# A change to a kernel

A Trainium2 kernel in raw Bass. Each change is traced through the code before it is run; then its result is given, and at the end why.

## The inputs

From the reference program:

~~~python
kernel_name = 'mk_gps_d2_gnn_r16_280b8b'
~~~

The reference program's inputs, by name, type and shape:

~~~text
x: float32 [3125, 256]
src: int32 [50000]
dst: int32 [50000]
edge_type_8: int32 [50000]
L0_gnn_W: float32 [8, 256, 256]
L0_gnn_attn_src: float32 [8, 32]
L0_gnn_attn_dst: float32 [8, 32]
L0_mix_W_qkv: float32 [256, 384]
L0_mix_W_out: float32 [128, 256]
L0_mix_b_out: float32 [256]
L0_ffn_Wr: float32 [256, 8]
L0_ffn_W1s: float32 [256, 1024]
L0_ffn_b1s: float32 [1024]
L0_ffn_W2s: float32 [1024, 256]
L0_ffn_b2s: float32 [256]
L0_ffn_W1p: float32 [8, 256, 1024]
L0_ffn_b1p: float32 [8, 1024]
L0_ffn_W2p: float32 [8, 1024, 256]
L0_ffn_b2p: float32 [8, 256]
L1_gnn_W1: float32 [256, 256]
L1_gnn_b1: float32 [256]
L1_gnn_W2: float32 [256, 256]
L1_gnn_att_src: float32 [256]
L1_gnn_att_dst: float32 [256]
L1_gnn_b2: float32 [256]
L1_mix_w_qkv: float32 [256, 768]
L1_mix_b_qkv: float32 [768]
L1_mix_norm_g: float32 [256]
L1_mix_norm_b: float32 [256]
L1_mix_w_fc1: float32 [256, 768]
L1_mix_b_fc1: float32 [768]
L1_mix_w_fc2: float32 [768, 256]
L1_mix_b_fc2: float32 [256]
L1_ffn_attention_mask: float32 [8, 1, 1, 256]
L1_ffn_wr: float32 [256, 1]
L1_ffn_br: float32 [1]
L1_ffn_w1: float32 [256, 1024]
L1_ffn_b1: float32 [1024]
L1_ffn_w2: float32 [1024, 256]
L1_ffn_b2: float32 [256]
~~~

## The kernel

This version passes the check below. Parts that the changes do not touch are left out, as marked.

~~~python
import itertools
from contextlib import ExitStack, contextmanager
import concourse.bass as bass
from concourse import mybir
ALU = mybir.AluOpType
ACT = mybir.ActivationFunctionType
AX = mybir.AxisListType
F32 = mybir.dt.float32
I32 = mybir.dt.int32
BF16 = mybir.dt.bfloat16
P = 128
N = 3125
D = 256
DC = D // P
NT = (N + P - 1) // P
NP = NT * P
TAIL = N - (NT - 1) * P
U = 5
# ... lines 19 to 21 left out
CH = 16
# ... lines 23 to 25 left out
def before(u, slots, unroll=U):
# ... lines 27 to 30 left out
def earlier(i, u, slots, unroll=U):
# ... lines 32 to 66 left out
    def sb(self, name, shape, dt=F32):
        return self.ctx.enter_context(self.nc.sbuf_tensor(name, shape, dt))
    def ps(self, name, shape, dt=F32):
        return self.ctx.enter_context(self.nc.psum_tensor(name, shape, dt))
# ... lines 71 to 76 left out
        of = slice(lo, lo + many)
# ... lines 78 to 87 left out
        of = slice(lo, lo + many)
# ... lines 89 to 98 left out
        def _(pool):
            pool.iota(c.iota[:], [[1, P]], 0, 0, allow_small_or_imprecise_dtypes=True)
            pool.iota(part[:], [[0, 1]], 0, 1, allow_small_or_imprecise_dtypes=True)
            pool.iota(c.head[:], [[P, DC], [-D0, H0]], 0, 1, allow_small_or_imprecise_dtypes=True)
            pool.iota(c.token[:], [[P, NT]], 0, 1, allow_small_or_imprecise_dtypes=True).then_inc(iotas, 1)
        @block.sync
        def _(sp):
            full = (NT - 1) * P
            sp.dma_start(x[:, 0:NT - 1, :], x_in[0:full].rearrange("(t p) d -> p t d", p=P)).then_inc(x_loaded, 16)
            sp.wait_ge(x_zeroed, 1)
            sp.dma_start(x[0:TAIL, NT - 1, :], x_in[full:N]).then_inc(x_loaded, 16)
            sp.wait_ge(x_loaded, 32)
# ... lines 111 to 136 left out
        self.ident = m.sb("ident", [P, P])
        self.slide = m.sb("slide", [P, 2 * CH + P, H0], BF16)
def layer_norm(nc, tag, c, x, xnt, xn=None, gain=None, bias=None):
# ... lines 140 to 146 left out
        turn = m.ps(tag + "turn", [P, U, 512])
# ... lines 148 to 225 left out
        turn = m.ps("turn0", [P, 2, 512])
        score = m.ps("score0", [P, DC, R0, 2 * H0])
        @block.sync
        def _(sp):
            sp.dma_start(w[:], a["L0_gnn_W"].rearrange("r o f -> (r o) f").rearrange("(q p) f -> p q f", p=P)).then_inc(w_loaded, 16)
            for s, n in enumerate(("attn_src", "attn_dst")):
                sp.dma_start(av[:, s, :], a["L0_gnn_" + n].rearrange("h d -> (h d)").rearrange("(k p) -> p k", p=P),
                             allow_slow_non_contiguous=True).then_inc(av_loaded, 16)
            sp.dma_start(cat[:, :, CK:CS], a["L0_mix_W_qkv"].rearrange("(k p) j -> p k j", p=P)[:, :, P:3 * P]).then_inc(kv_loaded, 16)
            sp.wait_ge(kv_loaded, 16)
        @block.vector
        def _(dve):
            dve.wait_ge(av_loaded, 32)
            for k in range(DC):
                for s in range(2):
                    dve.tensor_scalar(heads[:, k, s, :], c.head32[:, k, :], av[:, s, k:k + 1], None,
                                      ALU.mult).then_inc(blocked, 1)
# ... lines 243 to 273 left out
NB = (E + BLK - 1) // BLK
G = NB + NT - 1
# ... lines 276 to 289 left out
        self.last = m.sb("e_last", [BH, 2, BLK])
# ... lines 291 to 319 left out
        def _(dve):
            dve.memset(raw[:, 1, 1, :], FAR)
            dve.memset(raw[:, 0, 1, :], 0)
            dve.memset(raw[:, 2, 1, :], 0).then_inc(zeroed, 1)
# ... lines 324 to 329 left out
        def _(sp):
            sp.wait_ge(packed_up, 1)
            for h in range(2):
                sp.dma_start(packed[h * BH:(h + 1) * BH], pk[:, h, :]).then_inc(stored, 16)
            sp.wait_ge(stored, 32)
# ... lines 335 to 352 left out
        def _(pe):
            pe.matmul(total[:, 0:NT + 1], c.ones[0:BH, :], cnt[:], start=True, stop=True).then_inc(totalled, 1)
            for q, src in enumerate((rawf[:, 0], vrow)):
                for h in range(2):
                    for k in range(K2):
                        last = pe.transpose(turn[:, q, (h * K2 + k) * P:(h * K2 + k) * P + BH],
                                            src[:, h, k * P:(k + 1) * P], c.ident[0:BH, 0:BH])
                last.then_inc(block_turned, 1)
        @block.scalar
        def _(act):
            for q, dst in enumerate((e.block_src, e.block_row)):
                act.wait_ge(block_turned, q + 1)
                act.copy(dst[:].rearrange("p k (h b) -> p k h b", h=2),
                         turn[:, q, :].rearrange("p (h k b) -> p k h b", h=2, k=K2)[:, :, :, 0:BH]).then_inc(block_kept, 1)
# ... lines 367 to 587 left out
SLOPE = 0.2
PARTS = 3
def several(nc, engine, row, lo, many, top, waited=False):
# ... lines 591 to 593 left out
def split(dve, chain, base, src, parts, rest):
    dve.tensor_copy(parts(0), src).then_inc(chain, 1)
    for i in range(1, PARTS):
        dve.wait_ge(chain, base + 2 * i - 1)
        dve.tensor_tensor(rest, src if i == 1 else rest, parts(i - 1), ALU.subtract).then_inc(chain, 1)
        dve.wait_ge(chain, base + 2 * i)
        dve.tensor_copy(parts(i), rest).then_inc(chain, 1)
    dve.wait_ge(chain, base + 2 * PARTS - 1)
# ... lines 602 to 616 left out
        landed, stored = (landed0, landed1, landed2), (stored0, stored1, stored2)
# ... lines 618 to 621 left out
        of = m.sb("p_of", [P, 2, K2, U, H0 * R0])
        pick = m.sb("p_pick", [P, K2, U * H0 * R0])
        wq = m.sb("p_wq", [P, DC, P])
        wqt = m.sb("p_wqt", [P, DC, P])
# ... lines 626 to 634 left out
        ring = m.ps("p_ring", [P, 4, 512])
# ... lines 636 to 646 left out
        def _(pool):
            pool.wait_ge(preset, 1)
            for v in range(UNITS):
                if v >= 2:
                    pool.wait_ge(picked, v - 1)
                pool.tensor_tensor(of[:, v % 2], rid[:].rearrange("p h r -> p (h r)").unsqueeze(1).unsqueeze(1).broadcast_to([P, K2, U, H0 * R0]),
                                   e.rel[:, :, v * U:(v + 1) * U].unsqueeze(3).broadcast_to([P, K2, U, H0 * R0]), ALU.subtract).then_inc(masked, 1)
# ... lines 654 to 795 left out
        self.block, self.multiplied, self.kept = names
        self.xnt, self.w, self.mask, self.ring = xnt, w, mask, ring
        self.keys, self.vals, self.sc_src, self.sc = keys, vals, sc_src, sc
    def tiles(self, lo, hi):
        multiplied, kept, ring = self.multiplied, self.kept, self.ring
        @self.block.tensor
        def _(pe):
            for t in range(lo, hi):
                if t >= 2:
                    pe.wait_ge(kept, t - 1)
                for k in range(DC):
                    last = pe.matmul(ring[:, t % 2, 0:WIDE], self.xnt[:, k, t * P:(t + 1) * P], self.w[:, k, :], start=(k == 0), stop=(k == DC - 1))
                last.then_inc(multiplied, 1)
        @self.block.scalar
        def _(act):
            for t in range(lo, hi):
                act.wait_ge(multiplied, t + 1)
                act.activation(self.keys[:, t, :], ring[:, t % 2, 0:P], ACT.Identity, bias=self.mask[:, t:t + 1])
                act.copy(self.vals[:, t, :], ring[:, t % 2, P:2 * P])
                act.copy(self.sc_src[:, t, :], ring[:, t % 2, 2 * P:2 * P + R0 * H0])
                act.copy(self.sc[:, t, :], ring[:, t % 2, 2 * P + R0 * H0:WIDE]).then_inc(kept, 1)
# ... lines 817 to 847 left out
        turn, small = banks[:, 0:2, :], banks[:, 2, :]
# ... lines 849 to 946 left out
SLOTS = 14
LAG = 5
# ... lines 949 to 957 left out
        gathered = others[0:slots]
# ... lines 959 to 965 left out
        def _(pool):
            for b in range(NB):
                if b >= slots:
                    pool.wait_ge(freed, b - slots + 1)
                for k in range(K2):
                    pool.indirect_dma_start(rows[:, b % slots, k, :], None, table,
                                            bass.IndirectOffsetOnAxis(index[:, k, b:b + 1], 0)).then_inc(gathered[b % slots], 16)
# ... lines 973 to 1060 left out
        self.xnt_rows, self.x_rows, self.act_func, self.weights = xnt_rows, x_rows, act_func, weights
        self.fb = weights[2].shape[1]
        steps = []
        for lo in range(0, NT, 2):
# ... lines 1065 to 1070 left out
        self.up, self.shaped, self.down, self.biased, self.added = sems[0:5]
        self.turned, self.rows, self.parked = sems[5:8], sems[8:12], sems[12:16]
# ... lines 1073 to 1100 left out
        for lo, many, f, t in self.due[n]:
# ... lines 1102 to 1124 left out
        for lo, many, f, t in self.due[n]:
# ... lines 1126 to 1134 left out
        for lo, many, f, t in self.due[n - 4] if n >= 4 else ():
# ... lines 1136 to 1140 left out
        for lo, many, f, t in self.due[n - 2] if n >= 2 else ():
# ... lines 1142 to 1151 left out
RING, FREE = 28, CH + LEAD
# ... lines 1153 to 1155 left out
    mix_at = {8 * t + 4: t for t in range(NT)}
# ... lines 1157 to 1192 left out
        turn = m_.ps("at_turn", [P, 512])
# ... lines 1194 to 1196 left out
        def _(pool):
            for b in range(NB):
                if b >= RING:
                    pool.wait_ge(freed, b - RING + 1)
                for k in range(K2):
                    pool.indirect_dma_start(rows[:, b % RING, k, :], None, table,
                                            bass.IndirectOffsetOnAxis(e.block_row[:, k, b:b + 1], 0)).then_inc(gathered[b % RING], 16)
# ... lines 1204 to 1467 left out
        def _(pool):
            for t in tensors:
                pool.memset(t, 0.0)
NX = 8
# ... lines 1472 to 1479 left out
def route_and_share(nc, c, acc, degree, xnt, x, xn, router, weights, loads, best, slots, expert, rows):
# ... lines 1481 to 1489 left out
    with Mem(nc) as m, stage(nc, "router_loaded", "loaded", "divided", "joined", "stats", "varied", "preset", "rooted", "normed", "turned", "kept",
# ... lines 1491 to 1510 left out
        keep = m.sb("pl_keep", [P, NX, NT])
        tot = m.sb("pl_tot", [P, NX, NT])
        cum = m.sb("pl_cum", [P, NX, NT])
        upto, halves, pairs, odd, cum_pairs, cum_odd, edge, base, shift, odd_gid, beyond = (
            m.sb("pl_" + n, [P, NX]) for n in ("upto", "halves", "pairs", "odd", "cum_pairs", "cum_odd", "edge", "base", "shift",
                                               "odd_gid", "beyond"))
# ... lines 1517 to 1522 left out
        spare = m.sb("pl_spare", [P, 2, NT])
# ... lines 1524 to 1529 left out
        turn = m.ps("r_turn", [P, 512])
# ... lines 1531 to 1533 left out
        def _(sp):
            sp.dma_start(wr[:], router, allow_slow_non_contiguous=True).then_inc(router_loaded, 16)
            for dst, of in loads:
                sp.dma_start(dst, of, allow_slow_non_contiguous=True).then_inc(loaded, 16)
# ... lines 1538 to 1588 left out
            def keep(t):
                act.wait_ge(turned, t + 1)
                for k in range(DC):
                    last = act.copy(xnt[:, k, t * P:(t + 1) * P], turn[:, k * P:(k + 1) * P])
                last.then_inc(kept, 1)
# ... lines 1594 to 1614 left out
        def _(pool):
            pool.memset(minus_half[:], -0.5).then_inc(preset, 1)
            pool.wait_ge(preset, 1)
            for g in range(NT // U):
                of = slice(g * U, (g + 1) * U)
# ... lines 1620 to 1624 left out
        def _(dve):
            done = [0]
# ... lines 1627 to 1637 left out
            def prepare(g):
                of = slice(g * U, (g + 1) * U)
# ... lines 1640 to 1757 left out
        def _(pool):
            pool.memset(z[:], 0.0).then_inc(zeroed, 1)
            pool.wait_ge(zeroed, 1)
            for q in range(NSLOT // (8 * P)):
                pool.dma_start(rows[q * 8 * P:(q + 1) * 8 * P].rearrange("(k p) d -> p k d", p=P), z[:]).then_inc(stored, 16)
            pool.dma_start(out_rows[NSLOT:].rearrange("(k p) d -> p k d", p=P), z[:, 0:2]).then_inc(stored, 16)
            pool.wait_ge(stored, 16 * (NSLOT // (8 * P) + 1))
# ... lines 1765 to 1769 left out
def run_experts(nc, c, rows, out_rows, expert, w1p, b1p, w2p, b2p, hidden):
# ... lines 1771 to 1776 left out
    with Mem(nc) as m, stage(nc, "loaded0", "loaded1", "second0", "second1", "turned", "kept", "up", "shaped", "down", "out0", "out1",
                             "stored0", "stored1", "rows0", "rows1") as (
            block, loaded0, loaded1, second0, second1, turned, kept, up, shaped, down, out0, out1, stored0, stored1, rows0, rows1):
        loaded, second, out_made, stored = (loaded0, loaded1), (second0, second1), (out0, out1), (stored0, stored1)
# ... lines 1781 to 1789 left out
        turn = m.ps("x_turn", [P, DC, GM])
# ... lines 1791 to 1896 left out
def join_experts(nc, c, x, slots, best, out_rows, degree, dinv, w1, w1_in, xn, xnt, h1, table):
    depth = 4
    with Mem(nc) as m, stage(nc, "loaded", "cleared", "chain", "rooted", "added", "stats", "varied", "deviated", "normed", "turned", "kept",
# ... lines 1900 to 1904 left out
        turn = m.ps("je_turn", [P, 2, 512])
        prod = m.ps("je_prod", [P, 3, 512])
        @block.gpsimd
        def _(pool):
            for t in range(NT):
                if t >= depth:
                    pool.wait_ge(added, 2 * (t - depth + 1))
                for n in range(2):
                    pool.indirect_dma_start(y[:, t % depth, n, :], None, out_rows,
                                            bass.IndirectOffsetOnAxis(slots[:, n, t:t + 1], 0)).then_inc(got[t % depth], 16)
        @block.sync
        def _(sp):
            sp.dma_start(w1[:], w1_in).then_inc(loaded, 16)
            for lo in range(0, NT, U):
                sp.wait_ge(scaled, lo + U)
                sp.dma_start(table[lo * P:(lo + U) * P].rearrange("(t p) d -> p t d", p=P), h1[:, lo:lo + U, :]).then_inc(stored, 16)
            sp.wait_ge(stored, 16 * (NT // U))
        @block.vector
        def _(dve):
            done = [0]
# ... lines 1925 to 1957 left out
        def _(pe):
            def multiply(t):
                pe.wait_ge(kept, t + 1)
                if t >= 3:
                    pe.wait_ge(scaled, t - 2)
                for k in range(DC):
                    last = pe.matmul(prod[:, t % 3, 0:D], xnt[:, k, t * P:(t + 1) * P], w1[:, k, :], start=(k == 0), stop=(k == DC - 1))
                last.then_inc(multiplied, 1)
# ... lines 1966 to 2007 left out
def mlp(nc, tag, c, xnt, x, act_func, weights, ride=None):
# ... lines 2009 to 2012 left out
    with Mem(nc) as m, stage(nc, "up", "shaped", "down", "added", "biased", *(() if ride is None else ride[0].NAMES)) as (
# ... lines 2014 to 2020 left out
        def _(pe):
            with pe.Fori(0, NT // U) as j:
# ... lines 2023 to 2030 left out
                for u in range(U):
                    pe.wait_ge(added, j * U + u - before(u, 2) + 1 + CREDIT)
# ... lines 2033 to 2037 left out
        def _(act):
            act.sem_inc(shaped, CREDIT)
            with act.Fori(0, NT // U) as j:
                for f in range(fb):
                    act.wait_ge(up, j * fb + f + 1)
                    act.activation(hid[:, f, :].rearrange("p (n t) -> p n t", n=2), up_ps[:, f % 2, :, 0:half],
                                   act_func, bias=b1[:, f:f + 1]).then_inc(shaped, 1)
        @block.vector
        def _(dve):
            dve.sem_inc(added, CREDIT)
            if steps is not None:
                steps.start_dve(dve)
            with dve.Fori(0, NT // U) as j:
                for f in range(fb):
                    dve_beside(steps, dve, j, f, points)
                for u in range(U):
# ... lines 2054 to 2057 left out
                    dve.tensor_tensor(x[:, t, :], x[:, t, :], down_ps[:, u % 2, 0:D], ALU.add).then_inc(added, 1)
                    dve_beside(steps, dve, j, fb + u, points)
def load(nc, *pairs):
    with stage(nc, "loaded") as (block, loaded):
        @block.sync
        def _(sp):
# ... lines 2064 to 2069 stand in the diff
    return v.rearrange("(k p) -> p k", p=P)
LB = 4
def score2(nc, c, e, att_target, own, local_row, low_row, s, source, banks, room):
    units = NB // LB
# ... lines 2074 to 2077 left out
    width = 2 * PARTS
    with Mem(nc) as m, stage(nc, "hot", "low_hot", "matched", "low_matched", "scored", "masked", "picked", "low_scored", "high_made",
# ... lines 2080 to 2092 left out
        hit, own_hit, turn, pick = (banks[:, n:n + 2, :] for n in range(0, 8, 2))
# ... lines 2094 to 2096 left out
        def _(sp):
            pairs = local_row.rearrange("(b g) e -> b (g e)", g=U)
            blocks = low_row.rearrange("(b g) e -> b (g e)", g=LB)
            for v in range(units):
# ... lines 2101 to 2103 left out
                if v < UNITS:
                    if v >= 3:
                        sp.wait_ge(hot, v - 2)
                    sp.dma_start(brow[:, v % 3, :], pairs[v:v + 1].broadcast_to([P, BT * P])).then_inc(row[v % 3], 16)
# ... lines 2108 to 2144 left out
        def _(act):
            for q in range(2):
                act.wait_ge(red_turned, q + 1)
                act.copy(red[:, q], turn[0:HALF, q, :].rearrange("p (h e) -> p h e", h=2)).then_inc(red_kept, 1)
            for q in range(2):
                act.wait_ge(chosen, q + 1)
                act.copy(s[:, :, q, :], pick[0:BH, q, :].rearrange("p (h e) -> p h e", h=2)).then_inc(s_kept, 1)
        @block.vector
        def _(dve):
# ... lines 2154 to 2167 left out
            def finish(v):
# ... lines 2169 to 2171 left out
                if v < UNITS:
                    dve.wait_ge(matched, v + 1)
                    dve.tensor_reduce(dst[:, :, v * U:(v + 1) * U, :], hits[:, v % 2].rearrange("p k g (s w) -> p k g w s", w=2),
                                      AX.X, ALU.add).then_inc(scored, 1)
                dve.wait_ge(picked, v + 1)
                dve.tensor_reduce(source[:, :, v * LB:(v + 1) * LB, :].squeeze(3), mask[:, v % 2], AX.X, ALU.add).then_inc(low_scored, 1)
# ... lines 2178 to 2181 left out
            prepare(0)
            for v in range(units):
                if v + 1 < units:
                    prepare(v + 1)
# ... lines 2186 to 2192 stand in the diff
            sp.dma_start(w2e[:, :, 0:D], w2.rearrange("(k p) d -> p k d", p=P)).then_inc(loaded, 16)
            for s, v in enumerate((att_src, att_dst)):
                sp.dma_start(att[:, s, :], row_of(v).broadcast_to([P, D])).then_inc(loaded, 16)
        @block.vector
        def _(dve):
            dve.wait_ge(loaded, 48)
            for s in range(2):
# ... lines 2200 to 2295 stand in the diff
        rows = m.sb("cm_rows", [P, SLOTS, K2, D])
        one = m.sb("cm_one", [P, 2, K2, U, P])
        kv = m.sb("cm_kv", [P, KV, 2 * D])
        slot = kv[:, 0:2, :].rearrange("p b (s d) -> p (b s) d", s=2)
        high = m.sb("cm_high", [P, 1])
        off = m.sb("cm_off", [P, P])
        att = m.sb("cm_att", [P, DC, P])
# ... lines 2303 to 2306 left out
        attt = att
        gb = m.sb("cm_gb", [1, D])
        part = m.ps("cm_part", [P, deep, D])
        ring = m.ps("cm_ring", [P, 2, 512])
# ... lines 2311 to 2316 stand in the diff
                if b >= SLOTS:
                    pool.wait_ge(freed, b - SLOTS + 1)
                for k in range(K2):
                    pool.indirect_dma_start(rows[:, b % SLOTS, k, :], None, table,
                                            bass.IndirectOffsetOnAxis(e.block_src[:, k, b:b + 1], 0)).then_inc(gathered[b % SLOTS], 16)
        @block.sync
        def _(sp):
            for b in range(NB):
                sp.wait_ge(gathered[b % SLOTS], 16 * K2 * (b // SLOTS + 1))
                sp.sem_inc(ready, 1)
                if LAG <= b < NB - SLOTS + LAG:
                    pairs = sp.value_load(e.upto[0:1, b - LAG:b - LAG + 1], min_val=1, max_val=G)
                    sp.wait_ge(multiplied, pairs)
# ... lines 2330 to 2336 stand in the diff
                        pe.wait_ge(kv_kept, t - 1)
                    for k in range(DC):
                        pe.matmul(ring[:, t % 2, :], xnt[:, k, t * P:(t + 1) * P], wqkv[:, k, D:3 * D], start=(k == 0), stop=False)
                    pe.matmul(ring[:, t % 2, :], c.ones[0:1, :], bkv[:], start=False, stop=True).then_inc(kv_made, 1)
                if n in context_at:
                    t = context_at[n]
                    pe.wait_ge(kv_kept, t + 1)
                    for q in range(DC):
                        last = pe.matmul(context[:, q * P:(q + 1) * P], kv[:, t % KV, q * P:(q + 1) * P],
# ... lines 2346 to 2358 left out
                if n == done + 9:
# ... lines 2360 to 2365 left out
                    last.then_inc(folded, 1)
                if n in mix_at:
# ... lines 2368 to 2374 left out
                    for k in range(DC):
                        pe.matmul(ring[:, t % 2, 0:D], xnt[:, k, t * P:(t + 1) * P], g[:, k, :], start=(k == 0), stop=False)
                    pe.matmul(ring[:, t % 2, 0:D], c.ones[0:1, :], gb[:], start=False, stop=True).then_inc(mixed, 1)
                if n - 2 in norm_at:
                    t = norm_at[n - 2]
                    pe.wait_ge(normed, t + 1)
                    if t < 2:
                        pe.wait_ge(mix_added, NT)
                    else:
                        pe.wait_ge(norm_kept, t - 1)
# ... lines 2385 to 2390 stand in the diff
                    pe.wait_ge(hot, n // U + 1)
                pe.wait_ge(ready, at[u] + 1)
                if n >= deep and n % 2 == 0:
                    pe.wait_ge(summed, n - deep + 2)
                for k in range(K2):
                    last = pe.matmul(part[:, n % deep, :], one[:, n // U % 2, k, u, :],
                                     rows[:, bass.ds(at[u] % SLOTS, 1), k, :].squeeze(1), start=(k == 0), stop=(k == K2 - 1))
                last.then_inc(multiplied, 1)
        @block.scalar
        def _(act):
            def hots(j):
                if j >= 2:
                    act.wait_ge(multiplied, (j - 1) * U)
                for k in range(K2):
                    for u in range(U):
                        last = act.activation(one[:, j % 2, k, u, :], c.iota[:], ACT.Abs, bias=e.local[:, k, j * U + u:j * U + u + 1], scale=-1.0)
                last.then_inc(apart, 1)
# ... lines 2408 to 2414 stand in the diff
                    t = kv_at[n]
                    act.wait_ge(kv_made, t + 1)
                    if t >= KV:
                        act.wait_ge(in_context, t - KV + 1)
                    act.activation(kv[:, t % KV, 0:D], ring[:, t % 2, 0:D], ACT.Identity, scale=c.valid[:, t:t + 1])
                    act.copy(kv[:, t % KV, D:2 * D], ring[:, t % 2, D:2 * D]).then_inc(kv_kept, 1)
                if n == done + 2:
                    act.wait_ge(lowered, 1)
                    act.activation(att[:], att[:], ACT.Exp).then_inc(exped, 1)
                if n == norm + 1:
                    act.wait_ge(moments, 7)
                    act.activation(sd[:], vareps[:], ACT.Sqrt).then_inc(std, 1)
                if n - 2 in norm_at:
                    t = norm_at[n - 2]
                    act.wait_ge(norm_turned, t + 1)
                    for k in range(DC):
# ... lines 2431 to 2436 stand in the diff
            dve.tensor_scalar(off[:], c.iota[:], float(D1), None, ALU.is_ge).then_inc(masked, 1)
            dve.wait_ge(masked, 1)
# ... lines 2439 to 2445 stand in the diff
                if n == done + 1:
                    dve.wait_ge(in_context, NT)
                    dve.wait_ge(masked, 3)
                    for q in range(DC):
                        last = dve.scalar_tensor_tensor(out=att[:, q, :], in0=context[:, q * P:(q + 1) * P], scalar=D1 ** -0.5, in1=off[:],
# ... lines 2451 to 2453 left out
                    dve.tensor_reduce(top[:], att[:], AX.X, ALU.max).then_inc(reduced, 1)
                    dve.wait_ge(reduced, 1)
                    dve.tensor_tensor(att[:], att[:], top[:].unsqueeze(2).broadcast_to([P, DC, P]), ALU.subtract).then_inc(lowered, 1)
                if n == done + 4:
                    dve.wait_ge(exped, 1)
                    dve.tensor_reduce(total[:], att[:], AX.X, ALU.add).then_inc(totalled, 1)
# ... lines 2460 to 2462 left out
                    dve.tensor_tensor(att2[:], att[:], inv[:].unsqueeze(2).broadcast_to([P, DC, P]), ALU.mult).then_inc(scaled, 1)
# ... lines 2464 to 2466 left out
                if n == done + 11:
                    dve.wait_ge(folded, 1)
                    dve.tensor_copy(g[:], fold)
                    dve.tensor_copy(gb[:], turn[0:1, D:2 * D]).then_inc(fold_kept, 1)
                if n in mixed_at:
                    t = mixed_at[n]
                    dve.wait_ge(mixed, t + 1)
                    dve.tensor_tensor(x[:, t, :], x[:, t, :], ring[:, t % 2, 0:D], ALU.add).then_inc(mix_added, 1)
                    dve.wait_ge(mix_added, t + 1)
                    dve.bn_stats(st[:, t, :], x[:, t, :]).then_inc(stats, 1)
                if n == norm:
                    dve.wait_ge(stats, NT)
# ... lines 2479 to 2489 left out
                if n == norm + 2:
                    dve.wait_ge(std, 1)
# ... lines 2492 to 2499 left out
                    dve.tensor_tensor(rs[:], r0[:], r3[:], ALU.mult).then_inc(rstd, 1)
                    dve.wait_ge(rstd, 1)
                if n in norm_at:
                    t = norm_at[n]
                    if t >= 4:
# ... lines 2505 to 2510 stand in the diff
                    dve.wait_ge(multiplied, min(n + 2, G))
# ... lines 2512 to 2517 stand in the diff
    fb = 8
    half = U * P // 2
    points = fb + U
    chunks = [(lo, min(lo + 512, N)) for lo in range(0, N, 512)]
# ... lines 2522 to 2524 left out
    assert len(wide_at) == len(chunks)
    assert all(max([s for s, t in turn_at.items() if t <= min(NT, 4 * q + 4) - 1], default=-1) < s for s, q in wide_at.items())
# ... lines 2527 to 2530 left out
    with Mem(nc) as m, stage(nc, "fetched0", "fetched1", "router_loaded", "mlp_loaded", "copied", "chain", "joined", "divided",
# ... lines 2532 to 2537 left out
        some, n, inv_n, own, own2, den, inv = (m.sb("fi_" + k, [P, NT]) for k in ("some", "n", "inv_n", "own", "own2", "den", "inv"))
# ... lines 2539 to 2553 left out
        turn = m.ps("fi_turn", [P, 512])
# ... lines 2555 to 2644 left out
        def _(act):
            def keep(t):
                act.wait_ge(turned, t + 1)
                for k in range(DC):
                    last = act.copy(xnt[:, k, t * P:(t + 1) * P], turn[:, k * P:(k + 1) * P])
                last.then_inc(kept, 1)
# ... lines 2651 to 2674 left out
        def _(dve):
            done = [0]
# ... lines 2677 to 2680 left out
            def keep(t):
                dve.wait_ge(down, t + 1)
                dve.tensor_tensor(acc[:, t, 0:D], down_ps[:, t % 2, 0:D], b2[:], ALU.add).then_inc(added, 1)
# ... lines 2684 to 2695 left out
            def prepare(g, *between):
                of = [(u, g * U + u) for u in range(U)]
# ... lines 2698 to 2755 left out
def select_top(nc, c, w, cnt, gate, y, x, out):
    with Mem(nc) as m, stage(nc, "chain", "turned", "added", "stored") as (block, chain, turned, added, stored):
# ... lines 2758 to 2777 left out
        def _(dve):
            done = [0]
            def link(ins):
                done[0] += 1
                ins.then_inc(chain, 1)
                dve.wait_ge(chain, done[0])
# ... lines 2784 to 2802 left out
            for t in range(NT):
                dve.scalar_tensor_tensor(out=x[:, t, :], in0=y[:, t, :], scalar=gate[:, t, 0:1], in1=x[:, t, :],
                                         op0=ALU.mult, op1=ALU.add).then_inc(added, 1)
        @block.sync
        def _(sp):
            full = NT - U
            for lo in range(0, full, U):
                sp.wait_ge(added, lo + U)
                sp.dma_start(out[lo * P:(lo + U) * P].rearrange("(t p) d -> p t d", p=P), x[:, lo:lo + U, :]).then_inc(stored, 16)
            sp.wait_ge(added, NT)
# ... lines 2813 to 2836 stand in the diff
    low_row = nc.dram_tensor("low_row", [NB, BLK], BF16).ap()
    expert_in = nc.dram_tensor("expert_in", [NSLOT + 2 * P, D], F32).ap()
    expert_out = nc.dram_tensor("expert_out", [NSLOT + 2 * P, D], F32).ap()
    rows1 = nc.dram_tensor("rows1", [NP, D], F32).ap()
    rows2 = nc.dram_tensor("rows2", [NP, D], F32).ap()
    values = nc.dram_tensor("values0", [R0 * NP, RW], F32).ap()
    x_rows = nc.dram_tensor("x_rows", [P, NT, D], F32).ap()
    xnt_rows = nc.dram_tensor("xnt_rows", [P, DC, NP], F32).ap()
    with Mem(nc) as m:
# ... lines 2846 to 2848 left out
        xnt = store[:, NT * D:2 * NT * D].rearrange("p (k n) -> p k n", k=DC)
# ... lines 2850 to 2855 left out
        with Mem(nc) as m0:
# ... lines 2857 to 2860 left out
            spare = x[:].rearrange("p t d -> p (t d)")
            dst = spare[:, 0:K2 * G * H0].rearrange("p (k g h) -> p k g h", k=K2, h=H0)
            one = spare[:, K2 * G * H0:K2 * G * H0 + 2 * BT * P].rearrange("p (b k u q) -> p b k u q", b=2, k=K2, u=U)
            with Mem(nc) as m1:
                target = m1.sb("target0", [P, NT + 1, PARTS, R0 * H0], BF16)
# ... lines 2866 to 2868 left out
                with Mem(nc) as m2:
# ... lines 2870 to 2882 left out
                    sc, rest = (spare[:, n * NT * R0 * H0:(n + 1) * NT * R0 * H0].rearrange("p (t w) -> p t w", t=NT) for n in range(2))
                    ring = m2.ps("f_ring", [P, 2, 512])
# ... lines 2885 to 2895 left out
            with Mem(nc) as m1:
                acc0 = room[:, 0:(NT + 1) * (VW + 1)].rearrange("p (t w) -> p t w", w=VW + 1)
                attend(nc, c, e, xnt, a["x"], dst, one, g, bo, values, acc0)
                xn = m1.sb("xn0", [P, NT, D])
# ... lines 2900 to 2902 left out
        with Mem(nc) as m0:
            run_experts(nc, c, expert_in, expert_out, expert, *(a["L0_ffn_" + n] for n in ("W1p", "b1p", "W2p", "b2p")), 1024)
            dinv = m0.sb("dinv", [P, NT])
            bias2 = m0.sb("bias2", [P, D])
            shared = m0.sb("xn1_acc2", [P, (NT + 1) * (D + 2)])
            xn = shared[:, 0:NT * D].rearrange("p (t d) -> p t d", d=D)
            target = m0.sb("target2", [P, NT + 1, PARTS, 2], BF16)
            own = m0.sb("own2", [P, PARTS, NT], BF16)
# ... lines 2911 to 2917 stand in the diff
                    wqkv = m2.sb("wqkv1", [P, DC, 3 * D])
                    bkv = m2.sb("bkv1", [1, 2 * D])
                    bq = m2.sb("bq1", [P, DC])
                    gain = m2.sb("gain1", [P, DC])
                    shift = m2.sb("shift1", [P, DC])
                    with Mem(nc) as m3:
                        w1 = m3.sb("gw1", [P, DC, D])
                        with together(nc):
                            load(nc, (wqkv[:], a["L1_mix_w_qkv"].rearrange("(k p) j -> p k j", p=P)),
                                 (bkv[:], row_of(a["L1_mix_b_qkv"][D:3 * D])), (bq[:], columns_of(a["L1_mix_b_qkv"][0:D])),
                                 (gain[:], columns_of(a["L1_mix_norm_g"])), (shift[:], columns_of(a["L1_mix_norm_b"])))
                            join_experts(nc, c, x, slots, best, expert_out, degree, dinv, w1,
                                         a["L1_gnn_W1"].rearrange("(k p) d -> p k d", p=P), xn, xnt, h1, rows1)
# ... lines 2931 to 2943 stand in the diff
                scores = m1.sb("scores2", [P, K2, NB, 2])
                banks = m1.ps("banks2", [P, 8, 512])
                acc = shared[:].rearrange("p (t d) -> p t d", d=D + 2)
                with together(nc):
                    made = score2(nc, c, e, target, own, local_row, low_row, s2, source, banks, shared)
                    gate, down_ps = segment_softmax(nc, "sm2_", c, e, 1, 2, s2, source, scores, banks, *made)
                    aggregate(nc, "ag2_", c, e, e.block_src, rows2, 1, scores, acc, store[:], banks, gate,
                              MlpRide(xnt_rows, x_rows, ACT.Gelu, weights, down_ps, gate))
# ... lines 2952 to 2978 left out
~~~

## The check

Each version is built for the chip and then run in the instruction-level simulator with its race detector on. The run must end, and the outputs must be finite and agree with the reference within bounds. A version can fail by a data race, a semaphore race, a deadlock, NaN or inf, wrong values, a read of memory that it has not written, or a refusal by the build. The simulator fills memory that was never written with NaN and refuses most reads of bytes that still belong to an earlier tile.

## Change 1, to the kernel above

~~~diff
--- before.py
+++ after.py
@@ -2064,6 +2064,7 @@
             for dst, src in pairs:
                 sp.dma_start(dst, src, allow_slow_non_contiguous=True).then_inc(loaded, 16)
             sp.wait_ge(loaded, 16 * len(pairs))
+    return loaded, 16 * len(pairs)
 def row_of(v):
     return v.rearrange("(a d) -> a d", a=1)
 def columns_of(v):
@@ -2186,7 +2187,7 @@
                 finish(v)
     return (low_scored, units), (s_kept, 2), (picked, units)
 def fold_scores(nc, w2e, w2, att_src, att_dst, tmp):
-    with Mem(nc) as m, stage(nc, "loaded", "multiplied") as (block, loaded, multiplied):
+    with Mem(nc) as m, stage(nc, "loaded", "multiplied", "folded") as (block, loaded, multiplied, folded):
         att = m.sb("fs_att", [P, 2, D])
         @block.sync
         def _(sp):
@@ -2200,96 +2201,36 @@
                 dve.tensor_tensor(tmp[s][:], w2e[:, :, 0:D], att[:, s, :].unsqueeze(1).broadcast_to([P, DC, D]), ALU.mult).then_inc(multiplied, 1)
             for s in range(2):
                 dve.wait_ge(multiplied, s + 1)
-                dve.tensor_reduce(w2e[:, :, D + s], tmp[s][:], AX.X, ALU.add)
-def gcn_to_gat(nc, c, h, dinv, bias, w2e, own, target, table):
-    with Mem(nc) as m, stage(nc, "made", "turned", "relued", "multiplied", "kept", "stored", "chain", "split_up") as (
-            block, made, turned, relued, multiplied, kept, stored, chain, split_up):
-        z = m.sb("gg_z", [P, 4, D])
-        ht = m.sb("gg_ht", [P, 3, D])
-        out = m.sb("gg_out", [P, NT, D + 2])
-        tgt = m.sb("gg_tgt", [P, NT, 2])
-        rest = m.sb("gg_rest", [P, NT])
-        rest2 = m.sb("gg_rest2", [P, NT, 2])
-        both = m.sb("gg_both", [P, NT])
-        turn = m.ps("gg_turn", [P, 2, 512])
-        prod = m.ps("gg_prod", [P, 3, 512])
-        @block.vector
-        def _(dve):
-            def keep(t):
-                dve.wait_ge(multiplied, t + 1)
-                dve.tensor_copy(out[:, t, :], prod[:, t % 3, 0:D + 2]).then_inc(kept, 1)
-            dve.memset(target[:, NT], 0.0)
-            for t in range(NT):
-                if t >= 4:
-                    dve.wait_ge(turned, t - 3)
-                dve.scalar_tensor_tensor(out=z[:, t % 4, :], in0=h[:, t, :], scalar=dinv[:, t:t + 1], in1=bias[:],
-                                         op0=ALU.mult, op1=ALU.add).then_inc(made, 1)
-                if t >= 3:
-                    keep(t - 3)
-            for t in range(NT - 3, NT):
-                keep(t)
-            dve.wait_ge(kept, NT)
-            dve.tensor_copy(tgt[:, :, 0], out[:, :, D + 1])
-            dve.tensor_tensor(both[:], out[:, :, D], out[:, :, D + 1], ALU.add).then_inc(chain, 1)
-            dve.wait_ge(chain, 1)
-            dve.scalar_tensor_tensor(out=tgt[:, :, 1], in0=both[:], scalar=SLOPE, in1=both[:], op0=ALU.mult, op1=ALU.max).then_inc(chain, 1)
-            dve.wait_ge(chain, 2)
-            split(dve, split_up, 0, out[:, :, D], lambda s: own[:, s, :], rest[:])
-            split(dve, split_up, 2 * PARTS - 1, tgt[:], lambda s: target[:, 0:NT, s, :], rest2[:])
-        @block.tensor
-        def _(pe):
-            def multiply(t):
-                pe.wait_ge(relued, t + 1)
-                if t >= 3:
-                    pe.wait_ge(kept, t - 2)
-                for k in range(DC):
-                    last = pe.matmul(prod[:, t % 3, 0:D + 2], ht[:, t % 3, k * P:(k + 1) * P], w2e[:, k, :], start=(k == 0), stop=(k == DC - 1))
-                last.then_inc(multiplied, 1)
-            for t in range(NT):
-                pe.wait_ge(made, t + 1)
-                if t >= 2:
-                    pe.wait_ge(relued, t - 1)
-                for k in range(DC):
-                    last = pe.transpose(turn[:, t % 2, k * P:(k + 1) * P], z[:, t % 4, k * P:(k + 1) * P], c.ident[:])
-                last.then_inc(turned, 1)
-                if t:
-                    multiply(t - 1)
-            multiply(NT - 1)
-        @block.scalar
-        def _(act):
-            for t in range(NT):
-                act.wait_ge(turned, t + 1)
-                if t >= 3:
-                    act.wait_ge(multiplied, t - 2)
-                act.activation(ht[:, t % 3, :], turn[:, t % 2, 0:D], ACT.Relu).then_inc(relued, 1)
-        @block.sync
-        def _(sp):
-            for lo in range(0, NT, U):
-                sp.wait_ge(kept, lo + U)
-                sp.dma_start(table[lo * P:(lo + U) * P].rearrange("(t p) d -> p t d", p=P), out[:, lo:lo + U, 0:D]).then_inc(stored, 16)
-            sp.wait_ge(stored, 16 * (NT // U))
+                dve.tensor_reduce(w2e[:, :, D + s], tmp[s][:], AX.X, ALU.add).then_inc(folded, 1)
+    return folded, 2
 H1, D1 = 4, 64
-def convolve_and_mix(nc, c, e, xnt, wqkv, bkv, bq, table, acc, x, gain, shift, wqt, g):
+def convolve_and_mix(nc, c, e, xnt, wqkv, bkv, bq, table, acc, x, gain, shift, wqt, g, ready_for_gat,
+                     dinv, bias, w2e, own, target, gat_table, x_out, x_rows, xnt_rows):
     KV = 3
     deep = 8
     units = G // U
-    kv_at = {4 * t: t for t in range(NT)}
-    context_at = {4 * t + 3: t for t in range(NT)}
-    done = 4 * NT
-    mix_at = {done + 12 + 3 * t: t for t in range(NT)}
-    mixed_at = {done + 14 + 3 * t: t for t in range(NT)}
-    norm = done + 14 + 3 * NT
+    kv_at = {7 * t // 2: t for t in range(NT)}
+    context_at = {7 * t // 2 + 3: t for t in range(NT)}
+    done = 7 * NT // 2 + 1
+    mix_at = {done + 12 + 2 * t: t for t in range(NT)}
+    mixed_at = {done + 14 + 2 * t: t for t in range(NT)}
+    norm = done + 14 + 2 * NT
     norm_at = {norm + 3 + t: t for t in range(NT)}
-    assert norm + 5 + NT <= G
+    final_at = {NB + t: t for t in range(NT)}
+    assert norm + 5 + NT < NB and NB + NT - 1 == G
+    finish = G + 6
     with Mem(nc) as m, stage(nc, "ready", "freed", "apart", "hot", "multiplied", "summed", "kv_made", "kv_kept", "in_context",
                              "mixed", "mix_added", "q_turned", "q_kept", "masked", "raised", "reduced", "lowered", "exped",
                              "totalled", "inverted", "scaled", "att_turned", "att_kept", "folded", "fold_kept",
-                             "stats", "moments", "std", "rstd", "normed", "norm_turned", "norm_kept",
-                             *(f"gathered{b}" for b in range(SLOTS))) as (
+                             "stats", "moments", "std", "rstd", "normed", "norm_turned", "norm_kept", "grown", "x_parked", "xnt_parked",
+                             "made", "turned", "relued", "multiplied_out", "rows_kept", "scores_kept", "chain", "split_up",
+                             *(f"stored{b}" for b in range(4)), *(f"gathered{b}" for b in range(SLOTS))) as (
             block, ready, freed, apart, hot, multiplied, summed, kv_made, kv_kept, in_context,
             mixed, mix_added, q_turned, q_kept, masked, raised, reduced, lowered, exped,
             totalled, inverted, scaled, att_turned, att_kept, folded, fold_kept,
-            stats, moments, std, rstd, normed, norm_turned, norm_kept, *gathered):
+            stats, moments, std, rstd, normed, norm_turned, norm_kept, grown, x_parked, xnt_parked,
+            made, turned, relued, product, rows_kept, scores_kept, chain, split_up, *others):
+        stored, gathered = others[0:4], others[4:]
         st = m.sb("cm_st", [P, NT, 6])
         mean2, mean, gap, gap2, m2, var, vareps, sd, r0, r1, r2, r3, rs = (
             m.sb("cm_" + n, [P, NT]) for n in ("mean2", "mean", "gap", "gap2", "m2", "var", "vareps", "sd", "r0", "r1", "r2", "r3", "rs"))
@@ -2311,6 +2252,13 @@
         context = m.ps("cm_context", [P, 512])
         turn = m.ps("cm_turn", [P, 512])
         fold = context[:].rearrange("p (k d) -> p k d", k=DC)
+        spare = wqkv[:].rearrange("p k j -> p (k j)")
+        z = spare[:, 0:2 * D].rearrange("p (b d) -> p b d", d=D)
+        out = spare[:, 2 * D:6 * D].rearrange("p (b d) -> p b d", d=D)
+        ht = wqt
+        spare = att[:].rearrange("p q d -> p (q d)")
+        both_scores, tgt, rest2 = (spare[:, 2 * NT * v:2 * NT * (v + 1)].rearrange("p (t s) -> p t s", s=2) for v in range(3))
+        rest, sums = (spare[:, NT * v:NT * (v + 1)] for v in (6, 7))
         @block.gpsimd
         def _(pool):
             for b in range(NB):
@@ -2330,7 +2278,7 @@
                     sp.sem_inc(freed, 1)
         @block.tensor
         def _(pe):
-            for n in range(G):
+            for n in range(finish):
                 if n in kv_at:
                     t = kv_at[n]
                     if t >= 2:
@@ -2385,6 +2333,29 @@
                     for k in range(DC):
                         last = pe.transpose(ring[:, t % 2, k * P:(k + 1) * P], slot[:, t % 4, k * P:(k + 1) * P], c.ident[:])
                     last.then_inc(norm_turned, 1)
+                if n - 1 in final_at:
+                    t = final_at[n - 1]
+                    pe.wait_ge(made, t + 1)
+                    if t >= 2:
+                        pe.wait_ge(relued, t - 1)
+                    for k in range(DC):
+                        last = pe.transpose((context if t % 2 else turn)[:, k * P:(k + 1) * P], z[:, t % 2, k * P:(k + 1) * P], c.ident[:])
+                    last.then_inc(turned, 1)
+                if n - 3 in final_at:
+                    t = final_at[n - 3]
+                    if t == 0:
+                        pe.wait_ge(*ready_for_gat[0])
+                    if t < 2:
+                        pe.wait_ge(norm_kept, NT)
+                    else:
+                        pe.wait_ge(rows_kept, t - 1)
+                        pe.wait_ge(scores_kept, t - 1)
+                    pe.wait_ge(relued, t + 1)
+                    for k in range(DC):
+                        last = pe.matmul(ring[:, t % 2, 0:D + 2], ht[:, t % 2, k * P:(k + 1) * P], w2e[:, k, :], start=(k == 0), stop=(k == DC - 1))
+                    last.then_inc(product, 1)
+                if n >= G:
+                    continue
                 u = n % U
                 if u == 0:
                     at = several(nc, mybir.EngineType.PE, e.blk, n, U, NB - 1, waited=True)
@@ -2408,7 +2379,7 @@
                 act.wait_ge(apart, j + 1)
                 act.activation(one[:, j % 2], one[:, j % 2], ACT.Relu, bias=c.ones[:, 0:1], scale=-1.0).then_inc(hot, 1)
             hots(0)
-            for n in range(G):
+            for n in range(finish):
                 if n % U == 0 and n + U < G:
                     hots(n // U + 1)
                 if n in kv_at:
@@ -2431,6 +2402,33 @@
                         last = act.activation(xnt[:, k, t * P:(t + 1) * P], ring[:, t % 2, k * P:(k + 1) * P], ACT.Identity,
                                               scale=gain[:, k:k + 1], bias=shift[:, k:k + 1])
                     last.then_inc(norm_kept, 1)
+                    if t % U == U - 1:
+                        act.wait_ge(norm_kept, t + 1)
+                        of = slice((t - U + 1) * P, (t + 1) * P)
+                        act.dma_start(xnt_rows[:, :, of], xnt[:, :, of]).then_inc(xnt_parked, 16)
+                        act.wait_ge(grown, t + 1)
+                        act.dma_start(x_rows[:, t - U + 1:t + 1, :], x_out[:, t - U + 1:t + 1, :]).then_inc(x_parked, 16)
+                if n - 1 in final_at:
+                    t = final_at[n - 1]
+                    act.wait_ge(turned, t + 1)
+                    if t >= 2:
+                        act.wait_ge(product, t - 1)
+                    act.activation(ht[:, t % 2, :], (context if t % 2 else turn)[:, 0:D], ACT.Relu).then_inc(relued, 1)
+                if n - 4 in final_at:
+                    t = final_at[n - 4]
+                    act.wait_ge(product, t + 1)
+                    if t >= 4:
+                        act.wait_ge(stored[t % 4], 16 * (t // 4))
+                    act.copy(both_scores[:, t, :], ring[:, t % 2, D:D + 2]).then_inc(scores_kept, 1)
+                    act.copy(out[:, t % 4, :], ring[:, t % 2, 0:D]).then_inc(rows_kept, 1)
+                if n - 5 in final_at:
+                    t = final_at[n - 5]
+                    act.wait_ge(rows_kept, t + 1)
+                    act.dma_start(gat_table[t * P:(t + 1) * P], out[:, t % 4, :]).then_inc(stored[t % 4], 16)
+            act.wait_ge(xnt_parked, 16 * (NT // U))
+            act.wait_ge(x_parked, 16 * (NT // U))
+            for v in range(4):
+                act.wait_ge(stored[v], 16 * len(range(v, NT, 4)))
         @block.vector
         def _(dve):
             dve.tensor_scalar(high[:], c.part[:], float(D1), None, ALU.is_ge)
@@ -2439,7 +2437,8 @@
             dve.tensor_scalar(off[:], off[:], high[:, 0:1], None, ALU.is_equal).then_inc(masked, 1)
             dve.wait_ge(masked, 2)
             dve.tensor_scalar(off[:], off[:], -1.0, -NEG, ALU.add, ALU.mult).then_inc(masked, 1)
-            for n in range(G):
+            dve.memset(target[:, NT], 0.0)
+            for n in range(finish):
                 if n == 11:
                     dve.wait_ge(q_turned, 1)
                     dve.tensor_copy(wqt[:], turn[:].rearrange("p (q f) -> p q f", q=DC)).then_inc(q_kept, 1)
@@ -2505,6 +2504,18 @@
                         dve.wait_ge(norm_turned, t - 3)
                     dve.tensor_scalar(slot[:, t % 4, :], x[:, t, :], mean[:, t:t + 1], rs[:, t:t + 1],
                                       ALU.subtract, ALU.mult).then_inc(normed, 1)
+                    dve.tensor_tensor(x_out[:, t, :], x_out[:, t, :], x[:, t, :], ALU.add).then_inc(grown, 1)
+                if n in final_at:
+                    t = final_at[n]
+                    if t == 0:
+                        dve.wait_ge(*ready_for_gat[1])
+                    if t >= 2:
+                        dve.wait_ge(turned, t - 1)
+                    dve.wait_ge(summed, n)
+                    dve.scalar_tensor_tensor(out=z[:, t % 2, :], in0=acc[:, t, :], scalar=dinv[:, t:t + 1], in1=bias[:],
+                                             op0=ALU.mult, op1=ALU.add).then_inc(made, 1)
+                if n >= G:
+                    continue
                 if n % U == 0:
                     tiles = several(nc, mybir.EngineType.DVE, e.tile, n, U, NT)
                 if n % 2 == 0:
@@ -2512,6 +2523,14 @@
                 if n:
                     dve.wait_ge(summed, n)
                 dve.tensor_tensor(acc[:, tiles[n % U], :], acc[:, tiles[n % U], :], part[:, n % deep, :], ALU.add).then_inc(summed, 1)
+            dve.wait_ge(scores_kept, NT)
+            dve.tensor_copy(tgt[:, :, 0], both_scores[:, :, 1])
+            dve.tensor_tensor(sums, both_scores[:, :, 0], both_scores[:, :, 1], ALU.add).then_inc(chain, 1)
+            dve.wait_ge(chain, 1)
+            dve.scalar_tensor_tensor(out=tgt[:, :, 1], in0=sums, scalar=SLOPE, in1=sums, op0=ALU.mult, op1=ALU.max).then_inc(chain, 1)
+            dve.wait_ge(chain, 2)
+            split(dve, split_up, 0, both_scores[:, :, 0], lambda s: own[:, s, :], rest)
+            split(dve, split_up, 2 * PARTS - 1, tgt, lambda s: target[:, 0:NT, s, :], rest2)
 TAKEN = max(1, N // 2) - 1
 ROOM = 6912
 def finish(nc, c, acc, table, degree, bias, x, x_rows, room, xnt, router, mlp_in, w, cnt, gate):
@@ -2813,24 +2832,6 @@
             sp.dma_start(out[full * P:(NT - 1) * P].rearrange("(t p) d -> p t d", p=P), x[:, full:NT - 1, :]).then_inc(stored, 16)
             sp.dma_start(out[(NT - 1) * P:N], x[0:TAIL, NT - 1, :]).then_inc(stored, 16)
             sp.wait_ge(stored, (full // U + 2) * 16)
-def park(nc, x, y, xnt, x_rows, xnt_rows):
-    with stage(nc, "added", "x_parked", "xnt_parked") as (block, added, x_parked, xnt_parked):
-        @block.gpsimd
-        def _(pool):
-            for g in range(NT // U):
-                of = slice(g * U, (g + 1) * U)
-                pool.tensor_tensor(x[:, of, :], x[:, of, :], y[:, of, :], ALU.add).then_inc(added, 1)
-                if g:
-                    ago = slice((g - 1) * U, g * U)
-                    pool.wait_ge(added, g)
-                    pool.dma_start(x_rows[:, ago, :], x[:, ago, :]).then_inc(x_parked, 16)
-            pool.wait_ge(added, NT // U)
-            pool.dma_start(x_rows[:, NT - U:NT, :], x[:, NT - U:NT, :]).then_inc(x_parked, 16)
-            pool.wait_ge(x_parked, 16 * (NT // U))
-        @block.scalar
-        def _(act):
-            act.dma_start(xnt_rows, xnt).then_inc(xnt_parked, 16)
-            act.wait_ge(xnt_parked, 16)
 def program(nc, a, out):
     packed = nc.dram_tensor("packed", [NB, BLK], I32).ap()
     local_row = nc.dram_tensor("local_row", [G, BLK], BF16).ap()
@@ -2911,7 +2912,6 @@
             weights, loads = mlp_weights(m0, "ff1_", 768, *(a["L1_mix_" + n] for n in ("w_fc1", "b_fc1", "w_fc2", "b_fc2")))
             with Mem(nc) as m1:
                 h1 = room[:, 0:(NT + 1) * D].rearrange("p (t d) -> p t d", d=D)
-                h = h1[:, 0:NT, :]
                 w2e = m1.sb("gw2", [P, DC, D + 2])
                 bias1 = m1.sb("bias1", [P, D])
                 with Mem(nc) as m2:
@@ -2931,13 +2931,11 @@
                     wqt = m2.sb("wqt1", [P, DC, D])
                     g = m2.sb("g1", [P, DC, D])
                     with together(nc):
-                        fold_scores(nc, w2e, a["L1_gnn_W2"], a["L1_gnn_att_src"], a["L1_gnn_att_dst"], (wqt, g))
-                        load(nc, (bias1[:], row_of(a["L1_gnn_b1"]).broadcast_to([P, D])),
+                        folded = fold_scores(nc, w2e, a["L1_gnn_W2"], a["L1_gnn_att_src"], a["L1_gnn_att_dst"], (wqt, g))
+                        have = load(nc, (bias1[:], row_of(a["L1_gnn_b1"]).broadcast_to([P, D])),
                              (bias2[:], row_of(a["L1_gnn_b2"]).broadcast_to([P, D])), *loads)
-                        convolve_and_mix(nc, c, e, xnt, wqkv, bkv, bq, rows1, h1, xn, gain, shift, wqt, g)
-                with together(nc):
-                    park(nc, x, xn, xnt, x_rows, xnt_rows)
-                    gcn_to_gat(nc, c, h, dinv, bias1, w2e, own, target, rows2)
+                        convolve_and_mix(nc, c, e, xnt, wqkv, bkv, bq, rows1, h1, xn, gain, shift, wqt, g, (folded, have),
+                                         dinv, bias1, w2e, own, target, rows2, x, x_rows, xnt_rows)
             with Mem(nc) as m1:
                 s2 = m1.sb("s2", [BH, 2, 2, BLK])
                 source = m1.sb("source2", [P, K2, NB, 1])
~~~

### Trace

**Step 1, the hunks in order.**
- `load` returns `(loaded, 16 * len(pairs))`.
- `fold_scores` gains semaphore `folded`, raised by each of its two reduces into `w2e`, and returns `(folded, 2)`.
- `gcn_to_gat` goes, with its SBUF and its PSUM `gg_turn` and `gg_prod`.
- `convolve_and_mix` gets new step tables, `final_at`, `finish = G + 6` and more semaphores. It gets views `z` and `out` over `wqkv`, `ht = wqt`, and score views over `att`.
- PE gains transposes into `turn`/`context` and products into `ring`.
- ACT gains Relu, copies, stores to `gat_table`, and parking of `xnt` and `x_out`.
- DVE gains `grown`, `made`, the target memset and the final split.
- `park` goes. The caller passes the new operands and drops the second `together`.

**Step 2, returned semaphores.** `folded` rises on both `tensor_reduce` calls, and DVE has waited `loaded` 48 before them. PE waits `ready_for_gat[0]` = (folded, 2) at t = 0 before it reads `w2e`, so both the loaded columns and columns D, D+1 are covered. DVE waits `have`, the full count of that load, before `bias`. Duplicate stage names were already present (`multiplied`, `loaded`). `score2` returns its semaphores in the same manner. The body of `stage` is left out.

**Step 3, names and unpacking.** Name groups before `grown`: 9 + 9 + 7 + 7 = 32. Then come 3, 8 (`multiplied_out` unpacks as `product`), 4 stored and 14 gathered. `others[0:4]` and `others[4:]` match. Local `finish` hides the function only inside this one.

**Step 4, step tables.** `done` = 175//2 + 1 = 88 and `norm` = 88 + 14 + 50 = 152. The old assert had done = 100 and norm = 189, and needed 219 <= G, so NB = G - 24 >= 195. The new assert needs 152 + 5 + 25 = 182 < NB, which holds. Last kv step: 7·24//2 = 84; last context step 87, before 88. Last mixed step: 88 + 14 + 48 = 150, before 152.

**Step 5, kv and mix at the closer pace.** Does the three-slot kv ring still move? ACT at tile t waits `in_context` t-2, meaning context of tile t-3. For t = 10 (step 35) that is tile 7, PE step 24 + 3 = 27, which is earlier. Context of tile 10 at step 38 waits `kv_kept` 11, from ACT step 35. For mixing, tile t-2 is added at DVE step done+10+2t, two steps before PE mixes tile t at done+12+2t. DVE at such a step has needed pairs only up to that step. PE's own reuse wait for mixing is left out.

**Step 6, is `acc[:, t]` final at step NB+t?** Across pairs, each move raises block or tile or both, so blk + tile >= n, and blk <= NB-1 gives tile >= n-NB+1. At n = NB+t any real later pair has tile >= t+1. `dve.wait_ge(summed, n)` covers all previous adds. For t = 24, n = G and all G adds are waited. The construction of `e.tile` is left out, but G = NB+NT-1 is asserted and is the length of such a path.

**Step 7, deadlock in the final pipeline.** Tile t: DVE makes at NB+t; PE turns at +1; ACT Relu at +1; PE product at +3; ACT copies at +4; ACT stores at +5. At PE step n the `made` it needs comes from DVE step n-1. There the code stands before the `multiplied` wait of that step, which asks for min(n+1, G), so the cycle is avoided. An earlier DVE even step n-2 asks `multiplied` n, issued by PE through step n-1. PE product at step n waits `rows_kept` t-1, from ACT step n-1. That ACT step needs the turn from PE step n-1 and the product from n-2. `hots` at ACT step n waits pairs below n. Last trip: t = 24 stores at G+5, inside `range(G + 6)`. The `continue` at n >= G keeps registers and pairs from being touched.

**Step 8, slot reuse.**
- `z` has 2 slots. DVE waits `turned` t-1, so tile t-2 has been read.
- `turn`/`context` alternate. PE waits `relued` t-1, so that bank's reader is finished.
- `ht` has 2 slots. ACT waits `product` t-1.
- `ring` has 2 banks. PE waits `rows_kept` and `scores_kept` t-1, both copies of t-2. For t < 2, `norm_kept` NT closes the preceding user.
- `out` has 4 slots. At t = 4 ACT waits `stored[0]` 16, and at t = 24 it waits 96 = six stores. The end waits are 112, 96, 96, 96, the full totals.

No two engines use a bank here without a wait between them. `part` takes 4 banks, `ring` 2, `context` 1 and `turn` 1, eight altogether.

**Step 9, aliases.** `wqkv` holds 1536 floats: z 0..511, out 512..1535. Could PE still be reading weights there? The last kv read is step 84. DVE writes z after `summed` NB, which follows `multiplied` on later PE work, and matmuls complete in order. `wqt` is 2 x 256, the exact `ht` shape. The folding reads precede `turned` 1 on PE, which ACT awaits. `att` has 256 floats: scores 0..49, tgt 50..99, rest2 100..149, rest 150..174, sums 175..199, no overlap. Its last printed users lie near step done+9, long before NB+4. `turn` and `context` had DVE readers at done+11; the first PE transpose waits `made`, a later DVE increment. Some users in between are left out, though their steps end before `norm`.

**Step 10, parking.** Is the sum complete when stored? DVE adds `x[:, t]` after `stats` NT, past all `mix_added`, then raises `grown`. ACT at t = 4, 9, 14, 19, 24 waits `norm_kept` t+1 and stores 5 tiles of `xnt`, then waits `grown` t+1 and stores `x_out`. `grown` comes from DVE two steps earlier. The final waits of 16·5 match five DMAs each. Later tiles written meanwhile are disjoint. PE reads of `xnt` for mixing end before norm, since PE waits `mix_added` NT before its first norm transpose. All columns are covered, 25·128 = 3200.

**Step 11, tail of DVE.** `scores_kept` NT precedes the reads. `sums` is waited by chain 1 and `tgt` by chain 2. The first `split` raises `split_up` to 5 and the second starts at base 5. `rest` is distinct from `sums`. `target[:, NT]` is memset on DVE and is disjoint from tiles 0..24. Every added engine operand is in SBUF or PSUM, and DMAs take SBUF only. The store from `out` waits `rows_kept` t+1, so ACT's issue order is not leaned upon. The Trainium skill's rule that a same-engine read-after-write needs a semaphore is kept for `sums`, `tgt` and the split parts.

**Step 12, weighing.** No printed line gives a fault. The riskiest access is DVE's `z` over `wqkv` together with the early read of `acc[:, t]`, closed by `dve.wait_ge(summed, n)` and the pair-count bound. What remains is the unseen users of `att`, `turn` and `wqt` and the unseen pair tables. The forecast is a pass.

Verdict before the run: it passes the check (chance of passing: 83 in 100).

### Result

The version passed the check. It also gave the right result on a Trainium2 chip.

## Why change 1 passed

A near version failed with a data race:

~~~text
PsumBankConflict: PSUM bank conflict (core 0): PE WRITE(cm_turn) and the earlier Activation READ(cm_turn) both use PSUM bank 7, partitions 0-31, and nothing orders them: the earlier instruction is Activation instruction #2149 and engine PE is only synchronized with Activation instructions through #2137.
Prior Instruction I-40555 : ACT Activation wait:S[turned_19]>=1 out=[dt.float32@wqt1_set:[[512, 128], [1, 256]]] in=[dt.float32@cm_turn_set:[[512, 128], [1, 256]], 0, 1, 0] func=ActivationFunctionType.Relu  update:S[relued_19]++1
[cut]
~~~

From that version to this one:

~~~diff
--- before.py
+++ after.py
@@ -2340,5 +2340,5 @@
                         pe.wait_ge(relued, t - 1)
                     for k in range(DC):
-                        last = pe.transpose(turn[:, (t % 2 * DC + k) * P:(t % 2 * DC + k + 1) * P], z[:, t % 2, k * P:(k + 1) * P], c.ident[:])
+                        last = pe.transpose((context if t % 2 else turn)[:, k * P:(k + 1) * P], z[:, t % 2, k * P:(k + 1) * P], c.ident[:])
                     last.then_inc(turned, 1)
                 if n - 3 in final_at:
@@ -2414,5 +2414,5 @@
                     if t >= 2:
                         act.wait_ge(product, t - 1)
-                    act.activation(ht[:, t % 2, :], turn[:, t % 2 * D:(t % 2 + 1) * D], ACT.Relu).then_inc(relued, 1)
+                    act.activation(ht[:, t % 2, :], (context if t % 2 else turn)[:, 0:D], ACT.Relu).then_inc(relued, 1)
                 if n - 4 in final_at:
                     t = final_at[n - 4]
@@ -2420,4 +2420,5 @@
                     if t >= 4:
                         act.wait_ge(stored[t % 4], 16 * (t // 4))
+                    act.copy(both_scores[:, t, :], ring[:, t % 2, D:D + 2]).then_inc(scores_kept, 1)
                     act.copy(out[:, t % 4, :], ring[:, t % 2, 0:D]).then_inc(rows_kept, 1)
                 if n - 5 in final_at:
@@ -2514,8 +2515,4 @@
                     dve.scalar_tensor_tensor(out=z[:, t % 2, :], in0=acc[:, t, :], scalar=dinv[:, t:t + 1], in1=bias[:],
                                              op0=ALU.mult, op1=ALU.add).then_inc(made, 1)
-                if n - 4 in final_at:
-                    t = final_at[n - 4]
-                    dve.wait_ge(product, t + 1)
-                    dve.tensor_copy(both_scores[:, t, :], ring[:, t % 2, D:D + 2]).then_inc(scores_kept, 1)
                 if n >= G:
                     continue
~~~

The easiest break was in the late pipeline's PSUM. From tile 2 on, PE's only wait on ACT before it transposes tile t is `pe.wait_ge(relued, t - 1)`, so tile t-2 has been read, but ACT may still be in the Relu of tile t-1. At tile 1 there is no `relued` wait at all. The version is right because `(context if t % 2 else turn)` puts neighbouring tiles in different banks.

In the near version both tiles were halves of `turn[:, (t % 2 * DC + k) * P:...]`, one 2 KiB bank. The halves and that wait kept the bytes apart but not the bank. The message shows this pair: PE writing `cm_turn` in bank 7 against Activation #2149, the Relu reading `cm_turn`, with PE synchronized only through #2137. That Relu waits `turned` 1, so it is tile 0's, and the write is tile 1's, since from tile 2 on PE has waited `relued` 1. The rule comes from the PSUM skill page and the message: guard by bank and 32-partition quadrant, not by address.

The near version also read `ring[:, t % 2, ...]` from DVE and from ACT, with no printed wait between them. By the page, two readers collide as well, so likely a second conflict, not run separately. Both copies now stand on ACT, in queue order, and PE waits `rows_kept` and `scores_kept` before reuse.

`dve.wait_ge(summed, n)` covers the early read of `acc[:, t]`, and `continue` at `n >= G` stops the pair work.

The trace in hindsight. The forecast was right. Step 8 decided it: alternating `turn`/`context`, the `relued` t-1 wait, both `ring` copies on one engine, and eight banks (4 + 2 + 1 + 1, agreeing with bank 7 for `cm_turn`). Step 11 says "DMAs take SBUF only"; each added DMA writes DRAM from SBUF. Step 7 says that ACT step n-1 needs the product from PE step n-2. That holds for the copies, but the Relu's wait `product` t-1 needs the product from PE step n-1, which is still before step n, so no cycle arises. The other numbers recount correctly. Step 6 rested on the left-out construction of `e.tile`, and steps 5 and 9 on left-out waits and users of `att`, `turn` and `wqt`; the result settles these for the tested input. Step 12 ranked the aliases and `acc` above the bank alternation, which is where the near version failed.

To carry over. When a pipeline hands PSUM slots between PE and a reader with a lag of two tiles, check that neighbouring slots lie in different banks, not only in different bytes. Check too that two engines reading one bank are ordered.
